# A change to a kernel

A Trainium2 kernel in raw Bass. Each change is traced through the code before it is run; then its result is given, and at the end why.

## The inputs

From the reference program:

~~~python
kernel_name = 'mk_gnn_resnorm_d4_gnn_r16_3f6014'
~~~

The reference program's inputs, by name, type and shape:

~~~text
x: float32 [1875, 256]
src: int32 [60000]
dst: int32 [60000]
edge_type_2: int32 [60000]
edge_type_8: int32 [60000]
L0_gnn_conv_weights: float32 [8, 4, 256, 64]
L0_gnn_attn_l: float32 [8, 4, 64]
L0_gnn_attn_r: float32 [8, 4, 64]
L0_gnn_h_bias: float32 [256]
L1_gnn_W_rel: float32 [2, 256, 256]
L1_gnn_b_rel: float32 [2, 256]
L1_gnn_W_ih: float32 [1024, 256]
L1_gnn_b_ih: float32 [1024]
L1_gnn_b_hh: float32 [1024]
L1_gnn_W1: float32 [128, 256]
L1_gnn_b1: float32 [128]
L1_gnn_W2: float32 [128, 128]
L1_gnn_b2: float32 [128]
L1_gnn_W3: float32 [256, 128]
L1_gnn_b3: float32 [256]
L2_gnn_W_proj1: float32 [256, 256]
L2_gnn_b_proj1: float32 [256]
L2_gnn_W_l1: float32 [256, 256]
L2_gnn_b_l1: float32 [256]
L2_gnn_W_r1: float32 [256, 256]
L2_gnn_W_proj2: float32 [256, 256]
L2_gnn_b_proj2: float32 [256]
L2_gnn_W_l2: float32 [256, 256]
L2_gnn_b_l2: float32 [256]
L2_gnn_W_r2: float32 [256, 256]
L3_gnn_weight: float32 [256, 256]
L3_gnn_attn_l: float32 [4, 64]
L3_gnn_attn_r: float32 [4, 64]
~~~

## The kernel

This version passes the check below. Parts that the changes do not touch are left out, as marked.

~~~python
import concourse.bass as bass
from concourse import mybir
from contextlib import ExitStack
F32 = mybir.dt.float32
F16 = mybir.dt.float16
I32 = mybir.dt.int32
U16 = mybir.dt.uint16
ALU = mybir.AluOpType
ACT = mybir.ActivationFunctionType
AX = mybir.AxisListType
N = 1875
E = 60000
D = 256
P = 128
NT = -(-N // P)
NP = NT * P
NLAST = N - (NT - 1) * P
H = 4
HD = D // H
R8 = 8
R2 = 2
GR = 4
EP = GR * P * P
TILES = -(-E // P)
WIN = 16
WINS = -(-N // WIN)
NW = WINS * WIN
STEPS = E // P + WINS
SH = NT
KW = WIN * SH
PAD_DST = 2047
BIG = 1e30
EPS = 1e-5
Q = 4 * P
GB = 7
NGB = TILES // GB
assert NGB * GB == TILES and NGB % 2 == 1
N_IT = (NGB - 3) // 2
LINKS = 4 + 4 * N_IT + 4
FR = 8
HEAD = 2
GRPS = (STEPS - HEAD) // FR
assert HEAD + GRPS * FR == STEPS and GRPS % 2 == 1
CW = NW // 4
CN = 3 * P
NC = NP // CN
A_SLO, A_KEY, A_DJ, A_IDX, A_WS, A_WI, A_IOT = (STEPS * i for i in range(7))
A_SEL = 7 * STEPS
A_F = A_SEL + GR * STEPS
A_SUM = A_F + 4 * Q
A_DG = A_SUM + H * STEPS
A_OH = A_DG + Q
A_EV = A_OH + 2 * (P // 2 + KW)
A_BIG = A_EV + 2 * KW
A_W0 = A_BIG
A_XT0 = A_W0 + 2 * R8 * D
A_FS = A_XT0 + 2 * NP
A_IE = A_FS + 4 * 512
A_ID = A_IE + Q
A_S = A_BIG
A_FA = A_S + H * Q
A_BA = A_FA + H * Q
A_FL = A_BA + H * Q
A_ROW = A_FL + 4 * Q
A_FB = A_BIG
A_WOH = A_FB + FR * D
A_ACC = A_WOH + 4 * 64
A_X = 0
A_XT = A_X + 2 * NP
A_B1 = A_XT + 2 * NP
A_B2 = A_B1 + NT * (D + 2 * H)
A_CH = A_B2 + 2 * NP
A_WT = A_CH + 2 * NW
A_BI = A_WT + 3200
A_END = A_BI + 4 * D
assert A_ACC + WINS * 64 <= A_BI and A_ROW + 5 * Q <= A_END and A_ID + Q <= A_END
def build(nc, rec, x, xT, edge0, w0, a0l, a0r, cols, wrel, brow, wih, w1, w2, w3, b3, wp1, bp1, wl1, bl1, wr1, wp2, bp2, wl2, bl2, wr2,
          wt3, a3l, a3r, out):
    ctx = ExitStack()
    with ctx:
        sb = lambda n, s, d: ctx.enter_context(nc.sbuf_tensor(n, s, d))
        sem = lambda n: ctx.enter_context(nc.semaphore(n))
        feat_t = nc.dram_tensor("feat_table", (NP * R8, D), F32).ap()
        el_t = nc.dram_tensor("el_table", (NP * R8, H), F32).ap()
        er_t = nc.dram_tensor("er_table", (NP * R8, H), F32).ap()
        xt_t = nc.dram_tensor("xt_table", (NP, D + 2 * H), F32).ap()
        al_t = nc.dram_tensor("al_table", (NP, H), F32).ap()
        AR = sb("arena", [P, A_END], F32)
        ADJ = sb("adjacency", [P, R2, NW * SH], U16)
        ident = sb("ident", [P, P], F32)
        ones = sb("ones", [P, P], F32)
        ones16 = sb("ones16", [P, P], F16)
        iota128 = sb("iota128", [P, P], F16)
        iota480 = sb("iota480", [P, R2 * KW], F16)
        iota16 = sb("iota16", [P, WIN], F32)
        pcol = sb("pcol", [P, GR], F32)
        w16col = sb("w16col", [P, 1], F32)
        cnt = sb("cnt", [P, 2], F32)
        GI = sb("gather_idx", [P, 2, 2 * GB], I32)
        GO = sb("gather_out", [P, 2, 2 * GB * H], F32)
        FI = sb("feat_idx", [P, 2, FR], I32)
        FI0 = sb("feat_idx0", [P, HEAD], I32)
        BC = sb("bias_cols", [P, 32], F32)
        ST = sb("ln_stats", [P, NT, 6], F32)
        MV = sb("ln_mean_var", [P, NT, 2], F32)
        RS = sb("ln_rstd", [P, NT], F32)
        RC = sb("recip_count", [P, NT], F32)
        E3 = sb("edge_ends", [P, 2, NT], I32)
        S3 = sb("scores3", [P, 3, NT * H], F32)
        SC16 = sb("edge_cols", [P, 2, H * GR], F32)
        poolpad = sb("pool_pad", [P, 1], F32)
        RD = sb("lane_ends", [P, 2, GR * H], F32)
        PS = [ctx.enter_context(nc.psum_tensor(f"bank{i}", [P, 512], F32)) for i in range(8)]
        def ar(off, *dims, dt=None):
            n = 1
            for d in dims:
                n *= d
            v = AR[:, off:off + n]
            if len(dims) == 2:
                v = v.rearrange("p (a b) -> p a b", b=dims[1])
            elif len(dims) == 3:
                v = v.rearrange("p (a b c) -> p a b c", b=dims[1], c=dims[2])
            return v
        EARLY = ADJ[:, :, :].rearrange("p r k -> p (r k)").bitcast(F32)
        RL = EARLY[:, 0:4 * Q].bitcast(I32)
        RLv = RL.rearrange("p (n f) -> p n f", f=4)
        LI = EARLY[:, 4 * Q:5 * Q].bitcast(I32)
        LJ = EARLY[:, 5 * Q:6 * Q].bitcast(I32)
        IDd = EARLY[:, 6 * Q:7 * Q]
        IDm = EARLY[:, 7 * Q:8 * Q]
        AT = EARLY[:, 8 * Q:8 * Q + 4 * Q * 2].rearrange("p (a n) -> p a n", a=2)
        TMP = EARLY[:, 16 * Q:20 * Q]
        VL = EARLY[:, 20 * Q:20 * Q + 128].rearrange("p (k n) -> p k n", k=2)
        ELS = EARLY[:, 21 * Q:21 * Q + NT * 64].rearrange("p (t n) -> p t n", n=64)
        SLO, KEY, DJ, IDX, WS, IOT = (ar(o, STEPS) for o in (A_SLO, A_KEY, A_DJ, A_IDX, A_WS, A_IOT))
        WI = ar(A_WI, STEPS).bitcast(I32)
        SEL = ar(A_SEL, GR, STEPS)
        Fl = ar(A_F, 4, Q)
        DST = Fl[:, 2, :].rearrange("p (g e) -> p g e", g=GR)
        SUM = ar(A_SUM, Q, H)
        ALS = ar(A_SUM, STEPS, H)
        DG = ar(A_DG, Q)
        OHS = [AR[:, A_OH + k * (P // 2 + KW):A_OH + k * (P // 2 + KW) + P // 2].bitcast(F16) for k in range(2)]
        OHK = [AR[:, A_OH + k * (P // 2 + KW) + P // 2:A_OH + (k + 1) * (P // 2 + KW)].bitcast(F16) for k in range(2)]
        EV = [AR[:, A_EV + k * KW:A_EV + (k + 1) * KW].bitcast(U16).rearrange("p (r k) -> p r k", r=R2) for k in range(2)]
        W0 = ar(A_W0, 2, R8 * D)
        XT0 = ar(A_XT0, 2, NP)
        FS = ar(A_FS, 4, 512)
        IE, ID = ar(A_IE, Q), ar(A_ID, Q)
        S, FA, BA = ar(A_S, H, Q), ar(A_FA, H, Q), ar(A_BA, H, Q)
        FL = ar(A_FL, 4, Q)
        ROW = ar(A_ROW, 5, Q)
        FB = ar(A_FB, FR, D)
        WOH = ar(A_WOH, 4, 64)
        ACC = ar(A_ACC, WINS, 64)
        ACCf = ar(A_ACC, WINS * 64)
        ALSf = ar(A_SUM, STEPS * H)
        X, XT = ar(A_X, NT, D), ar(A_XT, 2, NP)
# ... lines 159 to 165 left out
        CH = ar(A_CH, 2, NW)
        HC = [ar(A_CH + k * 2 * CN, 2, CN) for k in range(2)]
        WREL = ar(A_WT, 2 * R2, D).rearrange("p (k r) n -> p k r n", k=2)
        WIH = ar(A_WT + 1024, 2, 3 * D)
# ... lines 170 to 173 left out
        TMP3 = ar(A_WT + 1040, D)
        BROW = ar(A_BI, 4, D)
        GT = ar(A_B1, 6, CN)
        CC, HN, X1, X2 = ar(A_B1 + 6 * CN, 2, CN), ar(A_B1 + 8 * CN, 2, CN), ar(A_B1 + 10 * CN, CN), ar(A_B1 + 11 * CN, CN)
        names = """ld_rec ld_w0 ld_xt ld_at ld_e3 consts fields idx_mm idx_ev vl_done tab_mm tab_ev tab_st
            feat_mm feat_ev diag_done bc_mm cmp_done ws_mm sel_ready fld_mm fld_ev steps_done
            a_oh a_mm a_ev a_add pool_link sum_done lane_in lane_mm lane_ev flags_in flags_mm
            tail_ready tail_mm cin_ready cin_mm exp_ready exp_done alpha_ready als_mm als_ev
            l_idx l_woh l_mm l_acc ld_x ld_bc ld_wt1 ht_ready ht_mm ht_add var_ready std_ready ln_done xt_mm
            xt_eva xt_evd h_mm h_ev m_mm m_ev chunk_ready chunk_used agg_eva agg_evd gate_mm gate_ev
            c_ready tc_ready hn_ready x1_mm x1_ev x2_mm x2_ev x3_mm x3_add ld_wt2 ld_wt3 p_mm p_ev
            cnt_acc cnt_mm cnt_ev o_mm o_ev o_ready sq_done nrm_done h_ready pool_gate vl3_done t_mm t_ev t_st
            g3 s3_ready s3_exp out_st dve_link""".split()
        s = {n: sem(n) for n in names}
        fs_st = [sem(f"feat_stored{i}") for i in range(4)]
        g_done = [sem(f"scores_gathered{i}") for i in range(2)]
        f_done = [sem(f"feat_gathered{i}") for i in range(FR)]
        block = ctx.enter_context(nc.Block())
        @block.sync
        def _(sp):
            sp.dma_start(RL.rearrange("p (g n) -> p g n", g=GR),
                         rec.rearrange("(g t e) f -> t g (e f)", g=GR, t=P)).then_inc(s["ld_rec"], 16)
            sp.dma_start(W0, w0.rearrange("(k p) n -> p k n", k=2)).then_inc(s["ld_w0"], 16)
            sp.dma_start(AT[:, 0, :], a0l.broadcast_to([P, R8 * D])).then_inc(s["ld_at"], 16)
            sp.dma_start(AT[:, 1, :], a0r.broadcast_to([P, R8 * D])).then_inc(s["ld_at"], 16)
            sp.dma_start(XT0, xT.rearrange("(k p) n -> p k n", k=2)).then_inc(s["ld_xt"], 16)
            sp.dma_start(E3[:, :, :], edge0).then_inc(s["ld_e3"], 16)
            sp.dma_start(BC[:, 0:20], cols).then_inc(s["ld_bc"], 16)
            sp.wait_ge(s["tab_ev"], 2)
            sp.dma_start(el_t.rearrange("(t p r) h -> p t (r h)", p=P, r=R8), ELS[:, :, 0:32]).then_inc(s["tab_st"], 16)
            sp.dma_start(er_t.rearrange("(t p r) h -> p t (r h)", p=P, r=R8), ELS[:, :, 32:64]).then_inc(s["tab_st"], 16)
            ft = feat_t.rearrange("(t p c r) d -> t p c (r d)", p=P, c=4, r=2)
            for i in range(NT * 4):
                sp.wait_ge(s["feat_ev"], i + 1)
                sp.dma_start(ft[i // 4, :, i % 4, :], FS[:, i % 4, :]).then_inc(fs_st[i % 4], 16)
            sp.wait_ge(s["l_acc"], STEPS + 1)
            sp.wait_ge(s["ht_ready"], 1)
            sp.dma_start(X[:, 0:NT - 1, :], x[0:(NT - 1) * P, :].rearrange("(t p) d -> p t d", p=P)).then_inc(s["ld_x"], 16)
            sp.dma_start(X[0:NLAST, NT - 1, :], x[(NT - 1) * P:N, :]).then_inc(s["ld_x"], 16)
            for r in range(R2):
                sp.dma_start(WREL[:, :, r, :], wrel[r, :, :].rearrange("(k p) n -> p k n", k=2)).then_inc(s["ld_wt1"], 16)
            sp.dma_start(WIH, wih.rearrange("(k p) n -> p k n", k=2)).then_inc(s["ld_wt1"], 16)
            sp.dma_start(W1s, w1.rearrange("(k p) n -> p k n", k=2)).then_inc(s["ld_wt1"], 16)
            sp.dma_start(W2s, w2).then_inc(s["ld_wt1"], 16)
            sp.dma_start(W3s, w3).then_inc(s["ld_wt1"], 16)
            for i, b in enumerate((brow[0:1, :], brow[1:2, :], b3)):
                sp.dma_start(BROW[0:1, i, :], b).then_inc(s["ld_wt1"], 16)
            sp.wait_ge(s["x3_mm"], NC)
            for i, w in enumerate((wp1, wl1, wr1, wp2, wl2, wr2)):
                sp.dma_start(W2L[i], w.rearrange("(k p) n -> p k n", k=2)).then_inc(s["ld_wt2"], 16)
            for i, b in enumerate((bp1, bl1, bp2, bl2)):
                sp.dma_start(BROW[0:1, i, :], b).then_inc(s["ld_wt2"], 16)
            sp.wait_ge(s["o_mm"], 2 * NT)
            sp.dma_start(WT3[:, :, 0:D], wt3.rearrange("(k p) n -> p k n", k=2)).then_inc(s["ld_wt3"], 16)
            sp.dma_start(A3[:, 0, :], a3l.broadcast_to([P, D])).then_inc(s["ld_wt3"], 16)
            sp.dma_start(A3[:, 1, :], a3r.broadcast_to([P, D])).then_inc(s["ld_wt3"], 16)
            sp.wait_ge(s["t_ev"], NT)
            sp.dma_start(xt_t.rearrange("(t p) n -> p t n", p=P), XT3).then_inc(s["t_st"], 16)
            sp.dma_start(al_t.rearrange("(t p) n -> p t n", p=P), XT3[:, :, D:D + H]).then_inc(s["t_st"], 16)
            sp.wait_ge(s["ln_done"], 4)
            sp.dma_start(out[0:(NT - 1) * P, :].rearrange("(t p) d -> p t d", p=P), X[:, 0:NT - 1, :]).then_inc(s["out_st"], 16)
            sp.dma_start(out[(NT - 1) * P:N, :], X[0:NLAST, NT - 1, :]).then_inc(s["out_st"], 16)
            sp.wait_ge(s["out_st"], 32)
        @block.gpsimd
        def _(pool):
            g = nc.gpsimd
            g.memset(ident[:, :], 0.0).then_inc(s["pool_link"], 1)
            g.memset(ones[:, :], 1.0)
            g.memset(ones16[:, :], 1.0)
            pool.wait_ge(s["pool_link"], 1)
            g.affine_select(out=ident[:, :], in_=ident[:, :], compare_op=ALU.not_equal, fill=1.0, base=0,
                            pattern=[[-1, P]], channel_multiplier=1)
            g.iota(iota128[:, :], pattern=[[1, P]], base=0, channel_multiplier=0, allow_small_or_imprecise_dtypes=True)
            g.iota(iota480[:, :], pattern=[[1, R2 * KW]], base=0, channel_multiplier=0, allow_small_or_imprecise_dtypes=True)
            g.iota(iota16[:, :], pattern=[[1, WIN]], base=0, channel_multiplier=0, allow_small_or_imprecise_dtypes=True)
            g.iota(IOT, pattern=[[1, STEPS]], base=0, channel_multiplier=0, allow_small_or_imprecise_dtypes=True)
            g.iota(pcol[:, :], pattern=[[P, GR]], base=0, channel_multiplier=1, allow_small_or_imprecise_dtypes=True)
            g.iota(w16col[:, :], pattern=[[0, 1]], base=0, channel_multiplier=WIN, allow_small_or_imprecise_dtypes=True)\
             .then_inc(s["consts"], 1)
            def issue(k, cols):
                g.tensor_copy(GI[:, k, 0:GB], IE[:, cols])
                g.tensor_copy(GI[:, k, GB:2 * GB], ID[:, cols]).then_inc(s["pool_link"], 1)
            def gathers(k):
                for j in range(2 * GB):
                    g.indirect_dma_start(out=GO[:, k, H * j:H * (j + 1)], out_offset=None,
                                         in_=(el_t if j < GB else er_t),
                                         in_offset=bass.IndirectOffsetOnAxis(ap=GI[:, k, j:j + 1], axis=0))\
                     .then_inc(g_done[k], 16)
            def collect(k, cols):
                g.tensor_tensor(SUM[:, cols, :].rearrange("p t h -> p (t h)"), GO[:, k, 0:GB * H],
                                GO[:, k, GB * H:2 * GB * H], ALU.add).then_inc(s["pool_link"], 1)
            BATCH = 2 * GB * 16
            g.memset(SUM[:, TILES:Q, :], 0.0).then_inc(s["pool_link"], 1)
            pool.wait_ge(s["idx_ev"], 2)
            pool.wait_ge(s["tab_st"], 32)
            for b in range(2):
                issue(b, slice(GB * b, GB * (b + 1)))
                pool.wait_ge(s["pool_link"], 3 + b)
                gathers(b)
            with pool.Fori(0, N_IT) as i:
                for k in range(2):
                    if k == 0:
                        pool.wait_ge(g_done[0], i * BATCH + BATCH)
                    else:
                        pool.wait_ge(g_done[1], i * BATCH + BATCH)
                    collect(k, bass.ds(i * (2 * GB) + GB * k, GB))
                    issue(k, bass.ds(i * (2 * GB) + GB * (k + 2), GB))
                    pool.wait_ge(s["pool_link"], i * 4 + (6 + 2 * k))
                    pool.sem_inc(s["pool_gate"], 1)
                    gathers(k)
            last = NGB - 1
            pool.wait_ge(g_done[0], (N_IT + 1) * BATCH)
            collect(0, slice(GB * (last - 2), GB * (last - 1)))
            issue(0, slice(GB * last, GB * NGB))
            pool.wait_ge(s["pool_link"], LINKS - 2)
            gathers(0)
            pool.wait_ge(g_done[1], (N_IT + 1) * BATCH)
            collect(1, slice(GB * (last - 1), GB * last))
            pool.wait_ge(g_done[0], (N_IT + 2) * BATCH)
            collect(0, slice(GB * last, GB * NGB))
            def feat(step_slot, idx_ap):
                g.indirect_dma_start(out=FB[:, step_slot, :], out_offset=None, in_=feat_t,
                                     in_offset=bass.IndirectOffsetOnAxis(ap=idx_ap, axis=0))\
                 .then_inc(f_done[step_slot], 16)
            for i in range(4):
                pool.wait_ge(fs_st[i], NT * 16)
            pool.wait_ge(s["l_acc"], 1)
            pool.wait_ge(s["l_idx"], 1)
            for st in range(HEAD):
                feat(st, FI0[:, st:st + 1])
            pool.wait_ge(s["l_idx"], 2)
            for u in range(FR):
                st = HEAD + u
                if st == FR:
                    pool.wait_ge(s["l_mm"], FR // 2)
                feat(st % FR, FI[:, 0, u:u + 1])
            with pool.Fori(0, (GRPS - 1) // 2) as i:
                for m in range(2):
                    pool.wait_ge(s["l_idx"], i * 2 + (3 + m))
                    pool.sem_inc(s["pool_gate"], 1)
                    for u in range(FR):
                        st = HEAD + FR * (1 + m) + u
                        if st % (FR // 2) == 0:
                            pool.wait_ge(s["l_mm"], i * (2 * FR) + (st - FR // 2))
                            pool.sem_inc(s["pool_gate"], 1)
                        feat(st % FR, FI[:, (m + 1) % 2, u:u + 1])
            CNTS = B2T[:, 0, 0:NW]
            for c in range(SH):
                pool.wait_ge(s["chunk_ready"], R2 * SH + c + 1)
                if c:
                    pool.wait_ge(s["cnt_acc"], c)
                if c == 0:
                    g.tensor_copy(CNTS, CH[:, 0, :]).then_inc(s["cnt_acc"], 1)
                else:
                    g.tensor_tensor(CNTS, CNTS, CH[:, c % 2, :], ALU.add).then_inc(s["cnt_acc"], 1)
            pool.wait_ge(s["ld_e3"], 16)
            pool.wait_ge(s["t_st"], 32)
            for t in range(NT):
                g.indirect_dma_start(out=AG3[:, t, :], out_offset=None, in_=al_t,
                                     in_offset=bass.IndirectOffsetOnAxis(ap=E3[:, 0, t:t + 1], axis=0)).then_inc(s["g3"], 16)
                g.indirect_dma_start(out=G3[:, t, :], out_offset=None, in_=xt_t,
                                     in_offset=bass.IndirectOffsetOnAxis(ap=E3[:, 1, t:t + 1], axis=0)).then_inc(s["g3"], 16)
        @block.scalar
        def _(act):
# ... lines 338 to 343 left out
            def a_evac(k):
                a.activation(EV[k].rearrange("p r k -> p (r k)"), PS[6 + k][:, 0:R2 * KW], ACT.Copy).then_inc(s["a_ev"], 1)
# ... lines 346 to 369 left out
            def ln_sqrt(n):
                act.wait_ge(s["var_ready"], n)
                a.activation(RS[:, :], MV[:, :, 1], ACT.Sqrt).then_inc(s["std_ready"], 1)
            def xt_evac(n):
                for q in range(4):
                    act.wait_ge(s["xt_mm"], 8 * n + 2 * q + 1)
                    w = min(512, NP - 512 * q)
                    a.activation(XT[:, 0, 512 * q:512 * q + w], PS[2 * q][:, 0:w], ACT.Copy).then_inc(s["xt_eva"], 1)
# ... lines 378 to 395 left out
            def agg_evac(dst, total):
                act.wait_ge(s["chunk_used"], total)
                for j in range(4):
                    a.activation(dst[:, 1, CW * j:CW * (j + 1)], PS[4 + j][:, 0:CW], ACT.Copy).then_inc(s["agg_eva"], 1)
# ... lines 400 to 426 left out
            for t in range(NT):
                act.wait_ge(s["t_mm"], t + 1)
                a.activation(XT3[:, t, :], PS[t % 4][:, 0:D + 2 * H], ACT.Copy).then_inc(s["t_ev"], 1)
            act.wait_ge(s["s3_ready"], 1)
            a.activation(S3[:, 0, :], S3[:, 0, :], ACT.Exp).then_inc(s["s3_exp"], 1)
            ln_sqrt(4)
        @block.vector
        def _(dve):
            v = nc.vector
            chain = [0]
            def link(ins):
                chain[0] += 1
                ins.then_inc(s["dve_link"], 1)
                dve.wait_ge(s["dve_link"], chain[0])
            dve.wait_ge(s["ld_rec"], 16)
            v.tensor_single_scalar(LI, RLv[:, :, 0], P - 1, ALU.bitwise_and)
            link(v.tensor_single_scalar(LJ, RLv[:, :, 0], 7, ALU.arith_shift_right))
            v.tensor_copy(Fl[:, 0, :], LI)
            v.scalar_tensor_tensor(Fl[:, 1, :], RLv[:, :, 2], float(KW), LJ, ALU.mult, ALU.add)
            v.tensor_copy(Fl[:, 2, :], RLv[:, :, 1])
            v.scalar_tensor_tensor(Fl[:, 3, :], RLv[:, :, 0], float(R8), RLv[:, :, 3], ALU.mult, ALU.add)
            link(v.tensor_scalar(IDm, RLv[:, :, 1], float(N - 1), float(R8), ALU.min, ALU.mult))
            v.tensor_tensor(IDd, IDm, RLv[:, :, 3], ALU.add).then_inc(s["fields"], 1)
            dve.wait_ge(s["idx_mm"], 1)
            v.tensor_copy(IE, PS[4][:, :]).then_inc(s["idx_ev"], 1)
            dve.wait_ge(s["idx_mm"], 2)
            v.tensor_copy(ID, PS[5][:, :]).then_inc(s["idx_ev"], 1)
            dve.wait_ge(s["ld_w0"], 16)
            dve.wait_ge(s["ld_at"], 32)
            for lr in range(2):
                for k in range(2):
                    link(v.tensor_tensor(TMP, W0[:, k, :], AT[:, lr, :], ALU.mult))
                    ins = v.tensor_reduce(VL[:, k, 32 * lr:32 * lr + 32], TMP.rearrange("p (r d) -> p r d", d=HD),
                                          AX.X, ALU.add)
                    ins.then_inc(s["vl_done"], 1)
                    dve.wait_ge(s["vl_done"], 2 * lr + k + 1)
            dve.wait_ge(s["consts"], 1)
            for g in range(GR):
                last = v.tensor_scalar(DG[:, P * g:P * (g + 1)], ident[:, :], DST[:, g, P - 1:P], None, ALU.mult)
            last.then_inc(s["diag_done"], 1)
            dve.wait_ge(s["tab_mm"], 1)
# ... lines 468 to 472 left out
            CMP = TMP[:, 0:STEPS // 2 + 1].bitcast(F16)[:, 0:STEPS]
            v.tensor_scalar(CMP, IOT, cnt[:, 1:2], None, ALU.is_ge).then_inc(s["cmp_done"], 1)
            dve.wait_ge(s["ws_mm"], 1)
            v.tensor_scalar(WS[:, 0:512], PS[5][:, :], 1.0, None, ALU.subtract)
# ... lines 477 to 501 left out
            v.memset(ADJ[:, :, :].rearrange("p r k -> p (r k)").bitcast(F32), 0.0).then_inc(s["a_add"], 1)
            def onehots(k, col):
                v.tensor_scalar(OHS[k], iota128[:, :], SLO[:, col], None, ALU.is_equal)
                v.tensor_scalar(OHK[k], iota480[:, :], KEY[:, col], None, ALU.is_equal).then_inc(s["a_oh"], 1)
            def add_step(k, step):
                w = dve.value_load(WI[0:1, bass.ds(step, 1)], min_val=0, max_val=WINS - 1)
                dst = ADJ[:, :, bass.ds(w * KW, KW)]
                v.tensor_tensor(dst, dst, EV[k], ALU.add).then_inc(s["a_add"], 1)
# ... lines 510 to 528 left out
            SUMf = SUM.rearrange("p t h -> p (t h)")
            v.scalar_tensor_tensor(SUMf, SUMf, 0.2, SUMf, ALU.mult, ALU.max).then_inc(s["lane_in"], 1)
            same = FL[:, 0, :].rearrange("p (g e) -> p g e", g=GR)
            sameb = FL[:, 1, :].rearrange("p (g e) -> p g e", g=GR)
# ... lines 533 to 550 left out
            def seg_scan(dst, op, mx, back, n):
# ... lines 552 to 556 left out
                def scans():
                    for h in range(H):
                        ins = v.tensor_tensor_scan(rev(dst[:, h, :]), rev(flags), rev(S[:, h, :]), ident_, op0, op)
                    return ins
# ... lines 561 to 578 left out
                else:
                    v.tensor_tensor(to, src, lk1, ALU.mult).then_inc(s["cin_ready"], 1)
                edge = S.rearrange("p h (g e) -> p h g e", g=GR)[:, :, :, e0]
                keep = SC16[:, 0, :].rearrange("p (h g) -> p h g", h=H)
# ... lines 583 to 592 left out
            link(v.tensor_tensor(flat(FA), flat(FA), flat(BA), ALU.max))
            v.tensor_tensor(flat(S), flat(S), flat(FA), ALU.subtract).then_inc(s["exp_ready"], 1)
            dve.wait_ge(s["exp_done"], 1)
            seg_scan(FA, ALU.add, False, 0, 3)
# ... lines 597 to 599 left out
            link(v.reciprocal(flat(FA), flat(FA)))
            v.tensor_tensor(flat(S), flat(S), flat(FA), ALU.mult).then_inc(s["alpha_ready"], 1)
            dve.wait_ge(s["als_mm"], H)
            v.memset(ACCf, 0.0).then_inc(s["l_acc"], 1)
            dve.wait_ge(s["als_ev"], H)
            def weigh(slot, st):
                wv = WOH[:, slot, :].rearrange("p (h j) -> p h j", h=H)
                al = ALSf[:, bass.ds(st * H, H)]
                col = bass.ds(st, 1)
                v.scalar_tensor_tensor(wv, iota16[:, :].rearrange("p (a j) -> p a j", a=1).to_broadcast([P, H, WIN]),
                                       DJ[:, col],
                                       al.rearrange("p (h a) -> p h a", a=1).to_broadcast([P, H, WIN]),
                                       ALU.is_equal, ALU.mult).then_inc(s["l_woh"], 1)
            def accumulate(bank, col):
                w = dve.value_load(WI[0:1, col], min_val=0, max_val=WINS - 1)
                dst = ACCf[:, bass.ds(w * 64, 64)]
                v.tensor_tensor(dst, dst, PS[bank][:, 0:64], ALU.add).then_inc(s["l_acc"], 1)
# ... lines 617 to 652 left out
            def layer_norm():
# ... lines 654 to 659 left out
                link(ins)
                v.tensor_scalar(MV[:, :, 1], MV[:, :, 1], EPS, None, ALU.add).then_inc(s["var_ready"], 1)
                dve.wait_ge(s["std_ready"], lns[0])
                link(v.reciprocal(RS[:, :], RS[:, :]))
# ... lines 664 to 666 left out
            def xt_evac(n):
                for q in range(4):
                    dve.wait_ge(s["xt_mm"], 8 * n + 2 * q + 2)
                    w = min(512, NP - 512 * q)
                    v.tensor_copy(XT[:, 1, 512 * q:512 * q + w], PS[2 * q + 1][:, 0:w]).then_inc(s["xt_evd"], 1)
# ... lines 672 to 674 left out
            for i in range(R2 * NC):
                r, c = i // NC, i % NC
                for j in range(3):
                    dve.wait_ge(s["m_mm"], 3 * i + j + 1)
                    v.tensor_scalar((M1, M2)[r][:, 3 * c + j, :], PS[4 + j][:, 0:D], 0.0, None, ALU.max).then_inc(s["m_ev"], 1)
            def agg_evac(dst, total):
                dve.wait_ge(s["chunk_used"], total)
                for j in range(4):
                    v.tensor_copy(dst[:, 0, CW * j:CW * (j + 1)], PS[j][:, 0:CW])
                v.memset(dst[:, :, NW:NP], 0.0).then_inc(s["agg_evd"], 1)
            agg_evac(XT, R2 * SH)
            for c in range(NC):
                dve.wait_ge(s["gate_ev"], 6 * c + 4)
                v.tensor_tensor(CC, GT[:, 0:2, :], GT[:, 2:4, :], ALU.mult).then_inc(s["c_ready"], 1)
                dve.wait_ge(s["tc_ready"], c + 1)
                dve.wait_ge(s["gate_ev"], 6 * c + 6)
                if c:
                    dve.wait_ge(s["x1_mm"], c)
                v.tensor_tensor(HN, CC, GT[:, 4:6, :], ALU.mult).then_inc(s["hn_ready"], 1)
                dve.wait_ge(s["x3_mm"], c + 1)
                xv = X[:, 3 * c:3 * c + 2, :].rearrange("p t d -> p (t d)")
# ... lines 696 to 702 left out
            for u in range(2):
                for c in range(SH):
                    if c >= 2:
                        dve.wait_ge(s["chunk_used"], base + u * SH + c - 1)
                        if u == 0:
                            dve.wait_ge(s["cnt_acc"], c - 1)
# ... lines 709 to 717 left out
                for t in range(NT):
# ... lines 719 to 722 left out
                    v.tensor_tensor_reduce(out=CH[:, 0, 0:D], in0=B1[:, t, :], in1=B1[:, t, :], scale=1.0, scalar=0.0,
                                           op0=ALU.mult, op1=ALU.add, accum_out=RS[:, t:t + 1]).then_inc(s["o_ready"], 1)
                dve.wait_ge(s["nrm_done"], u + 1)
                link(v.tensor_scalar(RS[:, :], RS[:, :], 1e-12, None, ALU.max))
# ... lines 727 to 747 left out
            xt_evac(3)
            dve.wait_ge(s["g3"], 16 * 2 * NT)
            a3 = lambda j: S3[:, j, :].rearrange("p (t h) -> p t h", h=H)
            link(v.tensor_tensor(a3(0), AG3, G3[:, :, D + H:D + 2 * H], ALU.add))
            link(v.scalar_tensor_tensor(S3[:, 0, :], S3[:, 0, :], 0.01, S3[:, 0, :], ALU.mult, ALU.max))
            m3 = S3[:, 1, 0:NT]
            link(v.tensor_reduce(m3, a3(0), AX.X, ALU.max))
            v.tensor_tensor(a3(0), a3(0), m3.rearrange("p (t a) -> p t a", a=1).to_broadcast([P, NT, H]),
                            ALU.subtract).then_inc(s["s3_ready"], 1)
            dve.wait_ge(s["s3_exp"], 1)
            link(v.tensor_reduce(m3, a3(0), AX.X, ALU.add))
            link(v.reciprocal(m3, m3))
            link(v.tensor_tensor(a3(0), a3(0), m3.rearrange("p (t a) -> p t a", a=1).to_broadcast([P, NT, H]), ALU.mult))
            for t in range(NT):
                gv = G3[:, t, 0:D].rearrange("p (h d) -> p h d", h=H)
                ins = v.tensor_tensor(gv, gv, S3[:, 0, H * t:H * t + H].rearrange("p (h a) -> p h a", a=1).to_broadcast([P, H, HD]), ALU.mult)
            link(ins)
            for t in range(NT):
                ins = v.tensor_reduce(T64[:, t, :], G3[:, t, 0:D].rearrange("p (h d) -> p d h", h=H), AX.X, ALU.add)
            link(ins)
            for t in range(NT):
                xv = X[:, t, :].rearrange("p (h d) -> p h d", h=H)
                ins = v.tensor_tensor(xv, xv, T64[:, t, :].rearrange("p (a d) -> p a d", a=1).to_broadcast([P, H, HD]), ALU.add)
            link(ins)
            layer_norm()
        @block.tensor
        def _(pe):
            mm = nc.tensor.matmul
            tr = nc.tensor.transpose
            pe.wait_ge(s["consts"], 1)
            pe.wait_ge(s["fields"], 1)
            for j, src in enumerate((Fl[:, 3, :], IDd)):
                for g in range(GR):
                    ins = tr(PS[4 + j][:, P * g:P * (g + 1)], src[:, P * g:P * (g + 1)], ident[:, :])
                ins.then_inc(s["idx_mm"], 1)
            pe.wait_ge(s["vl_done"], 4)
            pe.wait_ge(s["ld_xt"], 16)
            for t in range(NT):
                for k in range(2):
                    ins = mm(PS[t // 8][:, 64 * (t % 8):64 * (t % 8 + 1)], XT0[:, k, P * t:P * (t + 1)], VL[:, k, :],
                             start=(k == 0), stop=(k == 1))
            ins.then_inc(s["tab_mm"], 1)
            pe.wait_ge(s["diag_done"], 1)
            pe.wait_ge(s["idx_ev"], 2)
            mm(PS[4][:, :], ones[:, :], DG, start=True, stop=True).then_inc(s["bc_mm"], 1)
            pe.wait_ge(s["cmp_done"], 1)
            CMP = TMP[:, 0:STEPS // 2 + 1].bitcast(F16)[:, 0:STEPS]
            mm(PS[5][:, :], ones16[:, :], CMP[:, 0:512], start=True, stop=True)
            mm(PS[6][:, 0:STEPS - 512], ones16[:, :], CMP[:, 512:STEPS], start=True, stop=True).then_inc(s["ws_mm"], 1)
            def select(lhs, b0):
                for (bank, lo, hi) in ((b0, 0, 512), (b0 + 1, 512, STEPS)):
                    for g in range(GR):
                        ins = mm(PS[bank][:, 0:hi - lo], lhs(g), SEL[:, g, lo:hi], start=(g == 0), stop=(g == GR - 1))
                return ins
            pe.wait_ge(s["sel_ready"], 1)
# ... lines 803 to 816 left out
            for k in range(2):
                pe.wait_ge(s["a_oh"], k + 1)
                mm(PS[6 + k][:, 0:R2 * KW], OHS[k], OHK[k], start=True, stop=True).then_inc(s["a_mm"], 1)
            with pe.Fori(0, STEPS // 2 - 1) as i:
                for k in range(2):
                    pe.wait_ge(s["a_oh"], i * 2 + (3 + k))
                    pe.wait_ge(s["a_ev"], i * 2 + (1 + k))
                    mm(PS[6 + k][:, 0:R2 * KW], OHS[k], OHK[k], start=True, stop=True).then_inc(s["a_mm"], 1)
            pe.wait_ge(s["lane_in"], 1)
            for h in range(H):
# ... lines 827 to 850 left out
            def scatter(slot, woh, bank):
                for f in range(2):
                    ins = mm(PS[bank][:, 32 * f:32 * (f + 1)], FB[:, slot, P * f:P * (f + 1)],
                             WOH[:, woh, 32 * f:32 * (f + 1)], start=True, stop=True)
                ins.then_inc(s["l_mm"], 1)
# ... lines 856 to 875 left out
            def transpose_x(n, src, ready):
                pe.wait_ge(ready[0], ready[1])
                for q in range(4):
                    for k in range(2):
                        for j in range(min(4, NT - 4 * q)):
                            ins = tr(PS[2 * q + k][:, P * j:P * (j + 1)], src[:, 4 * q + j, P * k:P * (k + 1)], ident[:, :])
                        ins.then_inc(s["xt_mm"], 1)
                pe.wait_ge(s["xt_eva"], 4 * (n + 1))
                pe.wait_ge(s["xt_evd"], 4 * (n + 1))
            transpose_x(0, X, (s["ln_done"], 1))
            pe.wait_ge(s["ld_wt1"], 16 * 9)
            def hidden(i):
                r, c = i // NC, i % NC
                if i >= 2:
                    pe.wait_ge(s["h_ev"], 2 * (i - 1))
                for fo in range(2):
                    for k in range(2):
                        ins = mm(PS[2 * (i % 2) + fo][:, 0:CN], WREL[:, k, r, P * fo:P * (fo + 1)],
                                 XT[:, k, CN * c:CN * (c + 1)], start=(k == 0), stop=(k == 1))
                    ins.then_inc(s["h_mm"], 1)
# ... lines 896 to 910 left out
            def aggregate(mats, first):
                n = len(mats) * SH
                for c in range(n):
                    m, sh = mats[c // SH], c % SH
                    pe.wait_ge(s["chunk_ready"], first + c + 1)
                    for fo in range(2):
                        for j in range(4):
                            ins = mm(PS[4 * fo + j][:, 0:CW], m[:, sh, P * fo:P * (fo + 1)],
                                     CH[:, c % 2, CW * j:CW * (j + 1)], start=(c == 0), stop=(c == n - 1))
                    ins.then_inc(s["chunk_used"], 1)
# ... lines 921 to 923 left out
            for c in range(NC):
# ... lines 925 to 937 left out
                pe.wait_ge(s["x1_ev"], c + 1)
                mm(PS[7][:, 0:CN], W2s, X1, start=True, stop=True).then_inc(s["x2_mm"], 1)
                pe.wait_ge(s["x2_ev"], c + 1)
                for j in range(3):
# ... lines 942 to 947 left out
            for u in range(2):
# ... lines 949 to 967 left out
                for t in range(NT):
# ... lines 969 to 971 left out
                    for k in range(2):
                        mm(PS[b][:, 0:D], B2T[:, k, P * t:P * (t + 1)], Wl[:, k, :], start=(k == 0), stop=(k == 1))
                    mm(PS[b + 1][:, 0:D], ones[0:1, :], BROW[0:1, 1 + 2 * u, :], start=True, stop=False)
                    for k in range(2):
                        ins = mm(PS[b + 1][:, 0:D], XT[:, k, P * t:P * (t + 1)], Wr[:, k, :], start=False, stop=(k == 1))
                    ins.then_inc(s["o_mm"], 1)
                if u == 0:
                    transpose_x(2, B1, (s["h_ready"], 1))
            transpose_x(3, X, (s["ln_done"], 3))
            pe.wait_ge(s["vl3_done"], 1)
            for t in range(NT):
                if t >= 4:
                    pe.wait_ge(s["t_ev"], t - 3)
                for k in range(2):
                    ins = mm(PS[t % 4][:, 0:D + 2 * H], XT[:, k, P * t:P * (t + 1)], WT3[:, k, :], start=(k == 0), stop=(k == 1))
                ins.then_inc(s["t_mm"], 1)
def layout(i):
    import numpy as np
    c = np.ascontiguousarray
    g = {k: np.asarray(v) for k, v in i.items()}
    rec = np.zeros((EP, 4), np.int32)
    rec[:, 1] = PAD_DST
    rec[:E, 0] = g["src"]
    rec[:E, 1] = g["dst"]
    rec[:E, 2] = g["edge_type_2"]
    rec[:E, 3] = g["edge_type_8"]
    xT = np.zeros((D, NP), np.float32)
    xT[:, :N] = g["x"].T
    w_ih = g["L1_gnn_W_ih"].T
    pick = lambda a: np.concatenate([a[..., 0:D], a[..., 2 * D:4 * D]], -1)
    row = lambda a: c(a.reshape(1, -1))
    cols = c(np.concatenate([g["L0_gnn_h_bias"], g["L1_gnn_b_rel"].reshape(-1), pick(g["L1_gnn_b_ih"]),
                             pick(g["L1_gnn_b_hh"]), g["L1_gnn_b1"], g["L1_gnn_b2"]]).reshape(20, P).T)
    return [
        ("rec", rec), ("x", c(g["x"])), ("xT", xT), ("edge0", c(np.stack([g["src"][:NP], g["dst"][:NP]]).reshape(2, NT, P).transpose(2, 0, 1))),
        ("w0", c(g["L0_gnn_conv_weights"].transpose(2, 0, 1, 3).reshape(D, R8 * D))),
        ("a0l", row(g["L0_gnn_attn_l"])), ("a0r", row(g["L0_gnn_attn_r"])), ("cols", cols),
        ("wrel", c(g["L1_gnn_W_rel"].transpose(0, 2, 1))), ("brow", c(g["L1_gnn_b_rel"])),
        ("wih", c(pick(w_ih))),
# ... lines 1011 to 1018 left out
def kernel(**inputs):
    import concourse.bacc as bacc
    from concourse.bass_utils import run_bass_kernel_spmd as run
    nc = bacc.Bacc("TRN2", target_bir_lowering=False, num_devices=1)
    arrays, args = {}, []
    for name, a in layout(inputs):
        arrays["in_" + name] = a
        args.append(nc.dram_tensor("in_" + name, a.shape, mybir.dt.from_np(a.dtype), kind="ExternalInput").ap())
    args.append(nc.dram_tensor("out_0", (N, D), F32, kind="ExternalOutput").ap())
    build(nc, *args)
    r = run(nc, [arrays], core_ids=[0])
    return r.results[0]["out_0"]
~~~

## The check

Each version is built for the chip and then run in the instruction-level simulator with its race detector on. The run must end, and the outputs must be finite and agree with the reference within bounds. A version can fail by a data race, a semaphore race, a deadlock, NaN or inf, wrong values, a read of memory that it has not written, or a refusal by the build. The simulator fills memory that was never written with NaN and refuses most reads of bytes that still belong to an earlier tile. The race detector takes semaphore waits and drains, with what follows from them, as order. Queue order serves between TensorE's matmuls and transposes, except in the row-tile case below; on another engine it does not order a compute instruction's write after an earlier compute instruction's read, whatever the distance. It also counts as data races, when nothing orders them, two engines on one PSUM bank and 32-partition quadrant, reads included; two matmuls from different row tiles of one tiling mode into one bank and quadrant; and two Pool instructions in which different Q7 cores both read or both write the same 16 partitions, the cores being counted from each operand's start partition. A wait on an engine's compute instruction covers its earlier compute instructions. Most reads of SBUF or PSUM bytes last written under another tensor's name are refused, padding included.

## Change 1, to the kernel above

~~~diff
--- before.py
+++ after.py
@@ -84,6 +84,7 @@
         el_t = nc.dram_tensor("el_table", (NP * R8, H), F32).ap()
         er_t = nc.dram_tensor("er_table", (NP * R8, H), F32).ap()
         xt_t = nc.dram_tensor("xt_table", (NP, D + 2 * H), F32).ap()
+        sorted_t = nc.dram_tensor("sorted_records", (EP, 4), I32).ap()
         al_t = nc.dram_tensor("al_table", (NP, H), F32).ap()
         AR = sb("arena", [P, A_END], F32)
         ADJ = sb("adjacency", [P, R2, NW * SH], U16)
@@ -108,7 +109,9 @@
         E3 = sb("edge_ends", [P, 2, NT], I32)
         S3 = sb("scores3", [P, 3, NT * H], F32)
         SC16 = sb("edge_cols", [P, 2, H * GR], F32)
-        poolpad = sb("pool_pad", [P, 1], F32)
+        NXT = sb("next_tile", [P, GR, 4], I32)
+        FLG = sb("unsorted_flag", [P, 1], I32)
+        FLF = sb("unsorted_count", [P, 3], F32)
         RD = sb("lane_ends", [P, 2, GR * H], F32)
         PS = [ctx.enter_context(nc.psum_tensor(f"bank{i}", [P, 512], F32)) for i in range(8)]
         def ar(off, *dims, dt=None):
@@ -132,6 +135,20 @@
         TMP = EARLY[:, 16 * Q:20 * Q]
         VL = EARLY[:, 20 * Q:20 * Q + 128].rearrange("p (k n) -> p k n", k=2)
         ELS = EARLY[:, 21 * Q:21 * Q + NT * 64].rearrange("p (t n) -> p t n", n=64)
+        SB0 = 24 * Q
+        DT = EARLY[:, SB0:SB0 + Q]
+        DLO, DHI = EARLY[:, SB0 + Q:SB0 + 2 * Q], EARLY[:, SB0 + 2 * Q:SB0 + 3 * Q]
+        RT = EARLY[:, SB0 + 3 * Q:SB0 + 7 * Q].bitcast(I32)
+        LD = EARLY[:, SB0 + 7 * Q:SB0 + 8 * Q]
+        OL, OLT, DGc, TRI, TRIT, JNK = (EARLY[:, SB0 + 8 * Q + P * j:SB0 + 8 * Q + P * (j + 1)] for j in range(6))
+        JNK4 = EARLY[:, SB0 + 11 * Q:SB0 + 12 * Q]
+        HI16 = EARLY[:, SB0 + 10 * Q:SB0 + 10 * Q + 16]
+        CUR = EARLY[:, SB0 + 10 * Q + 16:SB0 + 10 * Q + 32]
+        TOT = EARLY[:, SB0 + 10 * Q + 32:SB0 + 10 * Q + 48]
+        RNK = EARLY[:, SB0 + 10 * Q + 48:SB0 + 10 * Q + 52]
+        POS = EARLY[:, SB0 + 10 * Q + 52:SB0 + 10 * Q + 53].bitcast(I32)
+        RS4 = EARLY[:, SB0 + 10 * Q + 56:SB0 + 10 * Q + 60].bitcast(I32)
+        NTL = GR * P
         SLO, KEY, DJ, IDX, WS, IOT = (ar(o, STEPS) for o in (A_SLO, A_KEY, A_DJ, A_IDX, A_WS, A_IOT))
         WI = ar(A_WI, STEPS).bitcast(I32)
         SEL = ar(A_SEL, GR, STEPS)
@@ -183,7 +200,7 @@
             xt_eva xt_evd h_mm h_ev m_mm m_ev chunk_ready chunk_used agg_eva agg_evd gate_mm gate_ev
             c_ready tc_ready hn_ready x1_mm x1_ev x2_mm x2_ev x3_mm x3_add ld_wt2 ld_wt3 p_mm p_ev
             cnt_acc cnt_mm cnt_ev o_mm o_ev o_ready sq_done nrm_done h_ready pool_gate vl3_done t_mm t_ev t_st
-            g3 s3_ready s3_exp out_st dve_link""".split()
+            flag_cmp flag_mm flag_ready srt_oh srt_hist srt_add srt_pre srt_pmm srt_a srt_b srt_c srt_d srt_e srt_put srt_link srt_in srt_t srt_tv ld_sorted g3 s3_ready s3_exp out_st dve_link""".split()
         s = {n: sem(n) for n in names}
         fs_st = [sem(f"feat_stored{i}") for i in range(4)]
         g_done = [sem(f"scores_gathered{i}") for i in range(2)]
@@ -192,7 +209,9 @@
         @block.sync
         def _(sp):
             sp.dma_start(RL.rearrange("p (g n) -> p g n", g=GR),
-                         rec.rearrange("(g t e) f -> t g (e f)", g=GR, t=P)).then_inc(s["ld_rec"], 16)
+                         rec[0:EP, :].rearrange("(g t e) f -> t g (e f)", g=GR, t=P)).then_inc(s["ld_rec"], 16)
+            sp.dma_start(NXT[:, :, :], rec[P:P + EP, :].rearrange("(g t e) f -> t g e f", g=GR, t=P)[:, :, 0, :])\
+              .then_inc(s["ld_rec"], 16)
             sp.dma_start(W0, w0.rearrange("(k p) n -> p k n", k=2)).then_inc(s["ld_w0"], 16)
             sp.dma_start(AT[:, 0, :], a0l.broadcast_to([P, R8 * D])).then_inc(s["ld_at"], 16)
             sp.dma_start(AT[:, 1, :], a0r.broadcast_to([P, R8 * D])).then_inc(s["ld_at"], 16)
@@ -250,6 +269,26 @@
             g.iota(pcol[:, :], pattern=[[P, GR]], base=0, channel_multiplier=1, allow_small_or_imprecise_dtypes=True)
             g.iota(w16col[:, :], pattern=[[0, 1]], base=0, channel_multiplier=WIN, allow_small_or_imprecise_dtypes=True)\
              .then_inc(s["consts"], 1)
+            pool.wait_ge(s["flag_ready"], 1)
+            unsorted = pool.value_load(FLG[0:1, 0:1], min_val=0, max_val=EP)
+            with pool.If(unsorted >= 1):
+                g.memset(TRI, 1.0).then_inc(s["srt_t"], 1)
+                g.memset(TRIT, 1.0).then_inc(s["srt_t"], 1)
+                pool.wait_ge(s["srt_t"], 2)
+                g.affine_select(out=TRI, in_=TRI, compare_op=ALU.is_gt, fill=0.0, base=0,
+                                pattern=[[-1, P]], channel_multiplier=1)
+                g.affine_select(out=TRIT, in_=TRIT, compare_op=ALU.is_gt, fill=0.0, base=0,
+                                pattern=[[1, P]], channel_multiplier=-1).then_inc(s["srt_tv"], 1)
+                pool.dma_start(RT.rearrange("p (t f) -> p t f", f=4),
+                               rec[0:EP, :].rearrange("(t e) f -> e t f", e=P)).then_inc(s["srt_in"], 16)
+                with pool.Fori(0, NTL) as i:
+                    pool.wait_ge(s["srt_e"], i + 1)
+                    pool.sem_inc(s["pool_gate"], 1)
+                    g.indirect_dma_start(out=sorted_t, out_offset=bass.IndirectOffsetOnAxis(ap=POS, axis=0),
+                                         in_=RS4, in_offset=None).then_inc(s["srt_put"], 16)
+                pool.wait_ge(s["srt_put"], 16 * NTL)
+                pool.dma_start(RL.rearrange("p (g n) -> p g n", g=GR),
+                               sorted_t.rearrange("(g t e) f -> t g (e f)", g=GR, t=P)).then_inc(s["ld_sorted"], 16)
             def issue(k, cols):
                 g.tensor_copy(GI[:, k, 0:GB], IE[:, cols])
                 g.tensor_copy(GI[:, k, GB:2 * GB], ID[:, cols]).then_inc(s["pool_link"], 1)
@@ -438,7 +477,77 @@
                 chain[0] += 1
                 ins.then_inc(s["dve_link"], 1)
                 dve.wait_ge(s["dve_link"], chain[0])
-            dve.wait_ge(s["ld_rec"], 16)
+            LDv = LD.rearrange("p (g e) -> p g e", g=GR)
+            LIf = EARLY[:, 7 * Q:8 * Q].rearrange("p (g e) -> p g e", g=GR)
+            def sort_records():
+                n = [0]
+                def slink(ins):
+                    n[0] += 1
+                    ins.then_inc(s["srt_link"], 1)
+                    dve.wait_ge(s["srt_link"], n[0])
+                v.tensor_copy(DT[:, 0:1], FLF[:, 0:1]).then_inc(s["srt_a"], 1)
+                dve.wait_ge(s["srt_pre"], 1)
+                slink(v.tensor_copy(DT, PS[1][:, :]))
+                DTi = JNK4.bitcast(I32)
+                slink(v.tensor_copy(DTi, DT))
+                slink(v.tensor_single_scalar(LI, DTi, P - 1, ALU.bitwise_and))
+                slink(v.tensor_single_scalar(LJ, DTi, 7, ALU.arith_shift_right))
+                v.tensor_copy(DLO, LI)
+                slink(v.tensor_copy(DHI, LJ))
+                slink(v.memset(CUR, 0.0))
+                dve.wait_ge(s["consts"], 1)
+                with dve.Fori(0, NTL) as i:
+                    v.tensor_scalar(OL, iota128[:, :], DLO[:, bass.ds(i, 1)], None, ALU.is_equal)
+                    v.tensor_scalar(HI16, iota16[:, :], DHI[:, bass.ds(i, 1)], None, ALU.is_equal).then_inc(s["srt_oh"], 1)
+                    dve.wait_ge(s["srt_hist"], i + 1)
+                    v.tensor_tensor(CUR, CUR, PS[3][:, 0:16], ALU.add).then_inc(s["srt_add"], 1)
+                    dve.wait_ge(s["srt_add"], i + 1)
+                v.tensor_copy(TOT, CUR).then_inc(s["srt_pmm"], 1)
+                dve.wait_ge(s["srt_pre"], 2)
+                slink(v.tensor_copy(TOT, PS[1][:, 0:16]))
+                slink(v.memset(JNK[:, 0:16], 1.0))
+                slink(v.tensor_tensor_scan(JNK[:, 16:32], JNK[:, 0:16], TOT, 0.0, ALU.mult, ALU.add))
+                slink(v.tensor_tensor(JNK[:, 16:32], JNK[:, 16:32], TOT, ALU.subtract))
+                slink(v.tensor_tensor(CUR, JNK[:, 16:32], PS[2][:, 0:16], ALU.add))
+                dve.wait_ge(s["srt_in"], 16)
+                dve.wait_ge(s["srt_tv"], 1)
+                K = 3
+                base = n[0]
+                with dve.Fori(0, NTL) as i:
+                    col = bass.ds(i, 1)
+                    v.tensor_scalar(OL, iota128[:, :], DLO[:, col], None, ALU.is_equal)
+                    v.tensor_scalar(HI16, iota16[:, :], DHI[:, col], None, ALU.is_equal)
+                    v.tensor_scalar(DGc, ident[:, :], DT[:, col], None, ALU.mult).then_inc(s["srt_oh"], 1)
+                    dve.wait_ge(s["srt_b"], i + 1)
+                    v.tensor_copy(OLT, PS[2][:, 0:P]).then_inc(s["srt_c"], 1)
+                    v.tensor_scalar(JNK, PS[1][:, 0:P], DT[:, col], None, ALU.is_equal).then_inc(s["srt_link"], 1)
+                    dve.wait_ge(s["srt_link"], i * K + (base + 1))
+                    v.tensor_tensor(JNK, JNK, TRI, ALU.mult).then_inc(s["srt_link"], 1)
+                    dve.wait_ge(s["srt_link"], i * K + (base + 2))
+                    v.tensor_reduce(RNK[:, 0:1], JNK, AX.X, ALU.add)
+                    dve.wait_ge(s["srt_d"], i + 1)
+                    v.tensor_tensor(JNK[:, 0:16], PS[0][:, 0:16], HI16, ALU.mult).then_inc(s["srt_link"], 1)
+                    dve.wait_ge(s["srt_link"], i * K + (base + 3))
+                    v.tensor_reduce(RNK[:, 1:2], JNK[:, 0:16], AX.X, ALU.add).then_inc(s["srt_add"], 1)
+                    dve.wait_ge(s["srt_add"], i * 2 + (NTL + 1))
+                    v.tensor_copy(RS4, RT[:, bass.ds(i * 4, 4)])
+                    v.tensor_tensor(POS, RNK[:, 0:1], RNK[:, 1:2], ALU.add).then_inc(s["srt_e"], 1)
+                    v.tensor_tensor(CUR, CUR, PS[3][:, 0:16], ALU.add).then_inc(s["srt_add"], 1)
+                    dve.wait_ge(s["srt_add"], i * 2 + (NTL + 2))
+                    dve.wait_ge(s["srt_put"], i * 16 + 16)
+                dve.wait_ge(s["ld_sorted"], 16)
+            dve.wait_ge(s["ld_rec"], 32)
+            dst_i = RLv[:, :, 1].rearrange("p (g e) -> p g e", g=GR)
+            v.tensor_copy(LDv, dst_i)
+            link(v.tensor_tensor(LIf[:, :, 0:P - 1], dst_i[:, :, 0:P - 1], dst_i[:, :, 1:P], ALU.is_gt))
+            link(v.tensor_tensor(LIf[:, :, P - 1], dst_i[:, :, P - 1], NXT[:, :, 1], ALU.is_gt))
+            v.tensor_reduce(FLF[:, 0:1], LIf.rearrange("p g e -> p (g e)"), AX.X, ALU.add).then_inc(s["flag_cmp"], 1)
+            dve.wait_ge(s["flag_mm"], 1)
+            v.tensor_copy(FLG[:, 0:1], PS[0][:, 0:1]).then_inc(s["flag_ready"], 1)
+            dve.wait_ge(s["flag_ready"], 1)
+            unsorted = dve.value_load(FLG[0:1, 0:1], min_val=0, max_val=EP)
+            with dve.If(unsorted >= 1):
+                sort_records()
             v.tensor_single_scalar(LI, RLv[:, :, 0], P - 1, ALU.bitwise_and)
             link(v.tensor_single_scalar(LJ, RLv[:, :, 0], 7, ALU.arith_shift_right))
             v.tensor_copy(Fl[:, 0, :], LI)
@@ -775,6 +884,29 @@
             mm = nc.tensor.matmul
             tr = nc.tensor.transpose
             pe.wait_ge(s["consts"], 1)
+            pe.wait_ge(s["flag_cmp"], 1)
+            mm(PS[0][:, 0:1], ones[:, :], FLF[:, 0:1], start=True, stop=True).then_inc(s["flag_mm"], 1)
+            pe.wait_ge(s["flag_ready"], 1)
+            unsorted = pe.value_load(FLG[0:1, 0:1], min_val=0, max_val=EP)
+            with pe.If(unsorted >= 1):
+                pe.wait_ge(s["srt_a"], 1)
+                for g in range(GR):
+                    ins = tr(PS[1][:, P * g:P * (g + 1)], LD[:, P * g:P * (g + 1)], ident[:, :])
+                ins.then_inc(s["srt_pre"], 1)
+                with pe.Fori(0, NTL) as i:
+                    pe.wait_ge(s["srt_oh"], i + 1)
+                    mm(PS[3][:, 0:16], OL, HI16, start=True, stop=True).then_inc(s["srt_hist"], 1)
+                pe.wait_ge(s["srt_pmm"], 1)
+                pe.wait_ge(s["srt_tv"], 1)
+                mm(PS[1][:, 0:16], ones[:, :], CUR, start=True, stop=True)
+                mm(PS[2][:, 0:16], TRIT, CUR, start=True, stop=True).then_inc(s["srt_pre"], 1)
+                with pe.Fori(0, NTL) as i:
+                    pe.wait_ge(s["srt_oh"], i + (NTL + 1))
+                    mm(PS[1][:, 0:P], ones[:, :], DGc, start=True, stop=True)
+                    tr(PS[2][:, 0:P], OL, ident[:, :])
+                    mm(PS[3][:, 0:16], OL, HI16, start=True, stop=True).then_inc(s["srt_b"], 1)
+                    pe.wait_ge(s["srt_c"], i + 1)
+                    mm(PS[0][:, 0:16], OLT, CUR, start=True, stop=True).then_inc(s["srt_d"], 1)
             pe.wait_ge(s["fields"], 1)
             for j, src in enumerate((Fl[:, 3, :], IDd)):
                 for g in range(GR):
@@ -989,7 +1121,7 @@
     import numpy as np
     c = np.ascontiguousarray
     g = {k: np.asarray(v) for k, v in i.items()}
-    rec = np.zeros((EP, 4), np.int32)
+    rec = np.zeros((EP + P, 4), np.int32)
     rec[:, 1] = PAD_DST
     rec[:E, 0] = g["src"]
     rec[:E, 1] = g["dst"]
~~~

### Trace

1. The diff in order.
   - DRAM `sorted_t` (EP, 4) is added.
   - `poolpad` goes; `NXT`, `FLG` and `FLF` come.
   - Views `DT` to `RS4` are cut from `EARLY` starting at 24*Q.
   - Nineteen semaphore names are added.
   - SP loads `rec[0:EP]` into `RL` and every next-tile record into `NXT`, both on `ld_rec`.
   - Pool waits `flag_ready`, loads a value and branches; the branch scatters into `sorted_t` and reloads `RL`.
   - DVE gains `sort_records`, a `ld_rec` wait of 32, the comparison, the flag, and a branch.
   - PE gains a one-column matmul into PS[0], a value load and a branch using PS[0..3].
   - `rec` grows to EP + P rows.

2. Views in `EARLY`. ADJ holds 2*1888*15 = 56640 uint16, which is 28320 fp32 columns. ELS ends at 21*512 + 960 = 11712, and SB0 = 12288. The highest new view, JNK4, ends at 36*512 = 18432, below 28320. The small views lie at SB0+10Q to SB0+10Q+60, while JNK ends at SB0+9.5Q. Nothing overlaps.

3. SBUF space is close, so bytes are added. A_END: A_B1 = 7680, A_B2 = 11640, A_CH = 15480, A_WT = 19256, A_BI = 22456, end 23480, hence 93920 bytes. ADJ takes 113280, giving 207200 together. The small tensors before the change are 512+512+256+256+960+64+16+4+8+112+448+64+8+128+360+120+60+60+120+720+128+4+128 = 5048, total 212248. The change adds 64+4+12-4 = 76, giving 212324. The Trainium skill's SBUF page gives about 208 KiB usable, 212992 bytes. Rounding each small tensor to 32 bytes gives 212448 before and, with +64+32+32-32, 212544 after. It fits by about 300 bytes even then.

4. Semaphore count. The old list has 101 names, plus 4+2+8 = 115; adding 19 gives 134, below the 256 of the hardware.

5. Loads. `rec` has 65536+128 rows, so `rec[P:P+EP]` ends exactly at its last row. Tile (g,t) has its next tile's first record at row (g*128+t+1)*128, which is element e=0 of the shifted view. The last one, row 65536, is padding with dst 2047 and is initialized. Shape [128,4,4] matches NXT. Two DMAs share `ld_rec`: could 16 be met by a mixture? DVE waits for 32, the complete sum of both, so neither can be partial. No other printed line waits on `ld_rec`.

6. DVE comparison. `LDv` and `LIf[:, :, 0:P-1]` read RL after 32. The second comparison fills column 127 of each group from `dst_i[:, :, P-1]` and `NXT[:, :, 1]`, both [128,4]. Each is followed by `link`, so the chain reaches 1 and then 2 with its own waits. `tensor_reduce` reads 4*128 columns, all written under the ADJ name: 127 by the first write and one by the second, per group. Only FLF column 0 is ever read, and it is written here. Integer inputs up to 2047 are exact in fp32.

7. Does the flag come out zero? The printed original layout puts dst in `rec` with no sort, and its windows of 16 destinations with STEPS = E//P + WINS and its segment scans depend on ordered destinations. Since that version passes, the drawn dst is ordered. Padding: 2047 > 2047 is false, and real destinations are at most 1874, so 59999→60000 is ascending. Every FLF entry is 0. The matmul by ones gives 0, and FLG becomes integer 0 on all partitions. Neither `min_val=0` nor `max_val=EP` is violated.

8. The cross-engine flag. PE waits `consts`, which covers the `ones` memset on Pool, then `flag_cmp` 1, and writes PS[0][:,0:1] with start=True. DVE waits `flag_mm` 1, reads PS[0] and writes FLG with `flag_ready` 1. Pool, PE and DVE each wait `flag_ready` before loading FLG. Could a later PE write to PS[0] meet the DVE read? PE waited `flag_ready` before the table matmuls, so that read is complete. The fp32 PSUM read with an int32 SBUF output is legal for VectorE.

9. WAR on reused bytes. `LIf` is the IDm range 7Q:8Q, read by `tensor_reduce` and rewritten later by `tensor_scalar(IDm, ...)`. DVE queue order would not serve, but DVE waits its own `flag_ready`, raised by an instruction after the reduce, and this covers it. LD is next overwritten by the ADJ memset, long after those waits; PE reads LD only inside the branch.

10. Cycle question: does the new Pool wait stop something DVE or PE needs first? Pool raises `consts` before waiting `flag_ready`. PE needs `consts` and `flag_cmp`; DVE needs only `ld_rec` and `flag_mm`. SP issues the loads unconditionally. The order loads → compare → matmul → flag → three branches contains no cycle. With the value 0, all three engines skip, so no `srt_*` count is left waiting, and `pool_link` keeps its original counts (the branch uses `srt_t`). `dve_link` is waited through `chain[0]`, which includes the two new links; `sort_records` uses `srt_link`.

11. The branch must still build. OL and `ident` are fp32, so the transpose types agree; OL and HI16 are fp32 for the histogram. The DVE instructions have at most one PSUM input: `tensor_tensor(JNK.., PS[0].., HI16)`, CUR with PS[3]. RS4 is [128,4] int32, the same as a row of `sorted_t`; POS is int32 [128,1]. Pool touches only SBUF. The RT load has 128*512 runs of 16 bytes on the Pool queue; the hang page of the Trainium skill warns that too many descriptors for the carveout may hang on that queue. It is not executed for ordered input, and no printed fact shows a refusal when built. This stays a residual risk.

12. Inside the unexecuted branch, DT is overwritten first from FLF and then from PS[1], and the loops depend on many counters. None of them runs at flag 0, so they cannot alter these outputs.

13. Weighing. The riskiest executed access is the reuse of the IDm bytes and of PS[0]; `dve.wait_ge(s["flag_ready"], 1)` and `pe.wait_ge(s["flag_ready"], 1)` close them. What remains is a build-time objection to the big Pool DMA or to the narrow SBUF margin, neither shown. The forecast is that it passes, with the sort skipped.

Verdict before the run: it passes the check (chance of passing: 80 in 100).

### Result

The version was refused by the build.

~~~text
ValueError: DMA of tensor adjacency needs 65536 descriptors, 4097 per DMA engine including its semaphore entry when spread over all 16 engines; the Pool's descriptor ring holds 1022 data descriptors plus one semaphore entry per engine, so at most 16352 data descriptors in all. One descriptor moves the last dimension of the access pattern, a run of 4 element(s) of 4 bytes, and the other dimensions repeat it 65536 times in total (access pattern [[28320, 128], [4, 512], [1, 4]]). Split this dma_start into several smaller ones (along the last dimension for a long row, along the first for many rows).
  line 1160, in kernel: build(nc, *args)
  line 256, in build: @block.gpsimd
  line 282, in _: pool.dma_start(RT.rearrange("p (t f) -> p t f", f=4),
~~~

## Trying a fix

Step 11 already found the load into `RT`, a view of `adjacency`. Its 128*512 runs are the message's 65536 descriptors, 4097 per engine with the semaphore entry, against 1022 data descriptors. A repair needs smaller pieces on `srt_in`, and the DVE wait must count them all.

~~~diff
--- before.py
+++ after.py
@@ -280,6 +280,8 @@
                 g.affine_select(out=TRIT, in_=TRIT, compare_op=ALU.is_gt, fill=0.0, base=0,
                                 pattern=[[1, P]], channel_multiplier=-1).then_inc(s["srt_tv"], 1)
-                pool.dma_start(RT.rearrange("p (t f) -> p t f", f=4),
-                               rec[0:EP, :].rearrange("(t e) f -> e t f", e=P)).then_inc(s["srt_in"], 16)
+                for j in range(8):
+                    pool.dma_start(RT.rearrange("p (t f) -> p t f", f=4)[:, 64 * j:64 * (j + 1), :],
+                                   rec[64 * P * j:64 * P * (j + 1), :].rearrange("(t e) f -> e t f", e=P)).then_inc(s["srt_in"], 16)
+                    pool.wait_ge(s["srt_in"], 16 * (j + 1))
                 with pool.Fori(0, NTL) as i:
                     pool.wait_ge(s["srt_e"], i + 1)
@@ -510,5 +512,5 @@
                 slink(v.tensor_tensor(JNK[:, 16:32], JNK[:, 16:32], TOT, ALU.subtract))
                 slink(v.tensor_tensor(CUR, JNK[:, 16:32], PS[2][:, 0:16], ALU.add))
-                dve.wait_ge(s["srt_in"], 16)
+                dve.wait_ge(s["srt_in"], 16 * 8)
                 dve.wait_ge(s["srt_tv"], 1)
                 K = 3
~~~

Each piece moves 128*64 = 8192 runs, 512 per engine, below 1022. The eight pieces cover all 512 tiles, and Pool waits for each before the next, so they never share the ring. DVE waits for 128, the full count. The reload of `RL` has only 512 runs. The remaining risk is a second build objection inside the three branches or in the SBUF total, which the first refusal hid; the flag path itself looks ordered. Chance of passing: 77 in 100.

The patched version passed the check.

The run confirms that pieces of 8192 descriptors build; the patched version was not run on a chip. The patch cures the fault. With the flag likely zero, as step 7 argues, the pieces were not executed. The wait after each piece gives up overlap between them, and no run tested whether it is needed. The load could also be issued from SP under its own `flag_ready` wait and `If`.

## Why change 1 failed

The builder sizes a Pool DMA where it is written, against the ring, so a flag that would be zero at run time does not help. The limit comes from the message. Before the change no such load existed: SP loaded the records, and Pool's printed DMAs were indirect row gathers.

On a chip. The build refuses this version, so no program exists and nothing reaches a chip.

The trace in hindsight. Step 11 met the fault and let it go. It wrote "It is not executed for ordered input, and no printed fact shows a refusal when built". It leaned on the branch being skipped, and it never divided. Step 13 repeated this with "neither shown". The Trainium skill's pages give 16-byte descriptors, rings of 16 partitions and a 16 KiB carveout per partition: 16 × 16384 / 16 = 16384 entries, about 1024 per engine, far fewer than the load needs.

Step 12 excused the whole branch in the same way and so missed a second fault, which is still in the patched version. `v.tensor_reduce(RNK[:, 0:1], JNK, AX.X, ALU.add)` reads `JNK`, and the write `v.tensor_tensor(JNK[:, 0:16], ...)` follows with only the `srt_d` wait between. That wait descends from `srt_c`, raised before the reduce, so nothing orders this write after the read. No run showed this race. A separate view for the 16-column product, such as `JNK4[:, 0:16]`, in that write and in the reduce that reads it would remove it. The semaphore and SBUF totals recount correctly.

To carry over. When a change adds a plain DMA on the Pool queue that is spread over all 16 engines, multiply all dimensions but the last, divide by 16 and compare with about 1022 per engine, even inside a branch that the test's data would skip.
